# A change to a kernel

A Trainium2 kernel in Tile for eight cores. Each change is traced through the code before it is run; then its result is given, and at the end why.

## The inputs

From the reference program:

~~~python
kernel_name = 'mk_perceiver_d1_seqx_r4_9ce5fa'
~~~

The reference program's inputs, by name, type and shape, before any split over the cores:

~~~text
x: bfloat16 [2, 256, 256]
ctx_1024: bfloat16 [2, 4096, 256]
L0_xattn_Wq: bfloat16 [256, 1024]
L0_xattn_bq: bfloat16 [1024]
L0_xattn_Wk: bfloat16 [256, 1024]
L0_xattn_bk: bfloat16 [1024]
L0_xattn_Wv: bfloat16 [256, 1024]
L0_xattn_bv: bfloat16 [1024]
L0_xattn_Wo: bfloat16 [1024, 256]
L0_xattn_bo: bfloat16 [256]
L0_attn_W_q: bfloat16 [256, 256]
L0_attn_W_k: bfloat16 [256, 256]
L0_attn_W_v: bfloat16 [256, 256]
L0_attn_W_o: bfloat16 [256, 256]
L0_attn_W_down_kv: bfloat16 [256, 64]
L0_attn_W_up_k: bfloat16 [64, 256]
L0_attn_W_up_v: bfloat16 [64, 256]
L0_ffn_w_gate: bfloat16 [704, 256]
L0_ffn_w_up: bfloat16 [704, 256]
L0_ffn_w_down: bfloat16 [256, 704]
~~~

## The kernel

This version passes the check below.

~~~python
import numpy as np
import concourse.bass as bass
from concourse import mybir
BF = mybir.dt.bfloat16
F32 = mybir.dt.float32
I32 = mybir.dt.int32
ACTF = mybir.ActivationFunctionType
ALU = mybir.AluOpType
AX = mybir.AxisListType
PE = mybir.EngineType.PE
ALL8 = [list(range(8))]
B = ("core_a",)
def input_shard_spec():
    four = ("core_b", "hbm")
    eight = ("core_a", "core_b", "hbm")
    return {
        "x": ("core_a", None, None),
        "ctx_1024": ("core_a", None, None),
        "L0_xattn_Wq": (None, four),
        "L0_xattn_Wk": (None, four),
        "L0_xattn_Wv": (None, four),
        "L0_xattn_bq": (four,),
        "L0_xattn_bk": (four,),
        "L0_xattn_bv": (four,),
        "L0_ffn_w_gate": (eight, None),
        "L0_ffn_w_up": (eight, None),
        "L0_ffn_w_down": (eight, None),
    }
def kernel(tc, ins, outs):
    nc = tc.nc
    x = ins["x"][0]
    ctx = ins["ctx_1024"][0]
    out = outs[0]
    pid_sp = nc.sync.partition_id()
    own_sp = (pid_sp & 3) * 64
    pid_v = nc.vector.partition_id()
    own_v = nc.s_assert_within((pid_v & 3) * 64, 0, 192)
    grp_v = nc.s_assert_within(pid_v & 4, 0, 4)
    pid_t = nc.tensor.partition_id()
    own_t = nc.s_assert_within((pid_t & 3) * 64, 0, 192)
    grp_t = nc.s_assert_within(pid_t & 4, 0, 4)
    t = np.arange(256, dtype=np.float32)
    dec = np.exp(-0.01 * np.abs(t[:, None] - t[None, :])).astype(np.float32) / 16.0
    dec = dec.reshape(2, 128, 4, 64).transpose(2, 1, 0, 3)
    dec_d = nc.inline_tensor(np.ascontiguousarray(dec.reshape(4 * 128, 128)), name="decay_tab")
    hm = (np.arange(128)[:, None] // 16 % 2 == np.arange(2)[None, :]).astype(np.float32)
    hm_d = nc.inline_tensor(np.ascontiguousarray(hm), name="headmask_tab")
    with (
        tc.sbuf_pool(name="sb", bufs=1) as sb,
        tc.sbuf_pool(name="wk", bufs=3) as wk,
        tc.psum_pool(name="psc", bufs=2) as psc,
        tc.psum_pool(name="ppj", bufs=2) as ppj,
        tc.psum_pool(name="pav", bufs=2) as pav,
    ):
        def T(shape, dt, name):
            return sb.tile(shape, dt, name=name)
        warm = T([128, 512], BF, "warm")
        nc.vector.memset(warm[:], 0.0)
        ones = T([1, 128], BF, "ones")
        nc.vector.memset(ones[:], 1.0)
        eps = T([128, 1], F32, "eps")
        nc.vector.memset(eps[:], 1e-5)
        ident = T([128, 128], BF, "ident")
        nc.gpsimd.memset(ident[:], 1.0)
        nc.gpsimd.affine_select(out=ident[:], in_=ident[:], pattern=[[-1, 128]], compare_op=ALU.is_equal, fill=0.0, base=0, channel_multiplier=1)
        vext = T([128, 2, 32, 130], BF, "vext")
        for e in range(2):
            nc.gpsimd.memset(vext[:, :, :, 65 * e + 64 : 65 * e + 65], 1.0)
        v2 = T([128, 2, 16, 17], BF, "v2")
        nc.gpsimd.memset(v2[:, :, :, 16:17], 1.0)
        def load_kp(name, src, eng):
            tl = T([128, 2, 256], BF, name)
            eng.dma_start(out=tl[:], in_=src.rearrange("(k p) n -> p k n", p=128))
            return tl
        nc.scalar.preload_act_table_set("natural_log_exp_and_others")
        x_sb = load_kp("x_sb", x, nc.sync)
        w_k = load_kp("w_k", ins["L0_xattn_Wk"], nc.scalar)
        w_v = load_kp("w_v", ins["L0_xattn_Wv"], nc.scalar)
        wq = load_kp("wq", ins["L0_xattn_Wq"], nc.scalar)
        cxT = [T([128, 2, 512], BF, f"cxT{i}") for i in range(8)]
        for i in range(8):
            nc.sync.dma_start_transpose(cxT[i][:], ctx[512 * i : 512 * i + 512, :])
        bq = T([128, 2], BF, "bq")
        bv = T([128, 2], BF, "bv")
        with nc.allow_non_contiguous_dma(reason="small"):
            nc.gpsimd.dma_start(out=bq[:], in_=ins["L0_xattn_bq"].rearrange("(k p) -> p k", p=128))
            nc.gpsimd.dma_start(out=bv[:], in_=ins["L0_xattn_bv"].rearrange("(k p) -> p k", p=128))
        wf = T([88, 3, 256], BF, "wf")
        nc.gpsimd.dma_start(out=wf[:, 0, :], in_=ins["L0_ffn_w_gate"][:, :])
        nc.gpsimd.dma_start(out=wf[:, 1, :], in_=ins["L0_ffn_w_up"][:, :])
        nc.gpsimd.dma_start(out=wf[:, 2, :], in_=ins["L0_ffn_w_down"][:, :].flatten().rearrange("(p f) -> p f", p=88))
        ak = load_kp("ak", ins["L0_attn_W_k"], nc.sync)
        av_ = load_kp("av_", ins["L0_attn_W_v"], nc.sync)
        adn = T([128, 2, 64], BF, "adn")
        nc.sync.dma_start(out=adn[:], in_=ins["L0_attn_W_down_kv"].rearrange("(k p) n -> p k n", p=128))
        auk = T([64, 256], BF, "auk")
        nc.sync.dma_start(out=auk[:], in_=ins["L0_attn_W_up_k"][:, :])
        auv = T([64, 256], BF, "auv")
        nc.sync.dma_start(out=auv[:], in_=ins["L0_attn_W_up_v"][:, :])
        wo = T([128, 8, 256], BF, "wo")
        nc.sync.dma_start(out=wo[:], in_=ins["L0_xattn_Wo"].rearrange("(k p) n -> p k n", p=128))
        bo = T([1, 256], BF, "bo")
        nc.sync.dma_start(out=bo[:], in_=ins["L0_xattn_bo"][:].unsqueeze(0))
        x_own = T([64, 256], BF, "x_own")
        nc.sync.dma_start(out=x_own[:], in_=x[bass.ds(own_sp, 64), :])
        dect = T([128, 2, 64], F32, "dect")
        nc.sync.dma_start(out=dect[:], in_=dec_d[bass.ds(own_sp * 2, 128), :].rearrange("p (t q) -> p t q", t=2))
        hmask = T([128, 2], F32, "hmask")
        nc.sync.dma_start(out=hmask[:], in_=hm_d[:, :])
        aq = load_kp("aq", ins["L0_attn_W_q"], nc.sync)
        ao = load_kp("ao", ins["L0_attn_W_o"], nc.sync)
        def stats2(src, name):
            st = wk.tile([128, 2, 6], F32, name=name + "_st")
            mv = wk.tile([128, 2, 2], F32, name=name + "_mv")
            rs = wk.tile([128, 2], F32, name=name + "_rs")
            for i in range(2):
                nc.vector.bn_stats(out=st[:, i], in_=src(i))
                nc.vector.bn_aggr(out=mv[:, i], in_=st[:, i])
            nc.scalar.activation(rs[:], mv[:, :, 1], ACTF.Ln, bias=eps[:])
            nc.scalar.activation(rs[:], rs[:], ACTF.Exp, scale=-0.5)
            return mv, rs
        def layernorm(dst, src, n, name):
            st = wk.tile([128, 6], F32, name=name + "_st")
            mv = wk.tile([128, 2], F32, name=name + "_mv")
            rs = wk.tile([128, 1], F32, name=name + "_rs")
            nc.vector.bn_stats(out=st[:n], in_=src)
            nc.vector.bn_aggr(out=mv[:n], in_=st[:n])
            nc.scalar.activation(rs[:n], mv[:n, 1:2], ACTF.Ln, bias=eps[:n])
            nc.scalar.activation(rs[:n], rs[:n], ACTF.Exp, scale=-0.5)
            nc.vector.tensor_scalar(dst, src, mv[:n, 0:1], rs[:n, 0:1], ALU.subtract, ALU.mult)
        kT = [T([128, 32, 128], BF, f"kT{p}") for p in range(2)]
        def evac(eng, dst, src):
            if eng is nc.scalar:
                eng.copy(dst, src)
            else:
                eng.tensor_copy(dst, src)
        R = [slice(0, 64), slice(64, 128)]
        def kproj(p, i, eng=None):
            pt = ppj.tile([128, 512], F32, name="ps_k", tag="pj")
            for k in range(2):
                nc.tensor.matmul(pt[:], w_k[:, k, 128 * p : 128 * p + 128], cxT[i][:, k, :], start=(k == 0), stop=(k == 1))
            evac(eng or nc.vector, kT[p][:, 4 * i : 4 * i + 4, :].rearrange("p t k -> p (t k)"), pt[:])
        def vproj(p, i, eng=None):
            pt = ppj.tile([128, 4, 128], F32, name="ps_v", tag="pj")
            for t in range(4):
                for k in range(2):
                    nc.tensor.matmul(pt[:, t, :], cxT[i][:, k, 128 * t : 128 * t + 128], w_v[:, k, 128 * p : 128 * p + 128], start=(k == 0), stop=(k == 1))
            dst = vext[:, p, 4 * i : 4 * i + 4, :].rearrange("p s (h d) -> p s h d", h=2)[:, :, :, 0:64]
            evac(eng or nc.vector, dst, pt[:].rearrange("p t (h d) -> p t h d", h=2))
        pex = {}
        def scores(p, s):
            pt = psc.tile([128, 2, 2, 256], F32, name="ps_s", tag="sc")
            for k in range(2):
                for e in range(2):
                    nc.tensor.matmul(pt[:, e, k, :], kT[p][R[e], 2 * s + k, :], qT[R[e], p, :], start=True, stop=True)
            ex = wk.tile([128, 2, 2, 256], BF, name="ex", tag="ex", bufs=4)
            nc.scalar.activation(ex[:], pt[:], ACTF.Exp)
            pex[(p, s)] = ex
        acc = {}
        def avmm(p, s):
            if s == 0:
                acc[p] = pav.tile([128, 2, 2, 65], F32, name="acc", tag="acc")
            ex = pex.pop((p, s))
            for k in range(2):
                for e in range(2):
                    for qt in range(2):
                        nc.tensor.matmul(acc[p][:, qt, e, :], ex[:, e, k, 128 * qt : 128 * qt + 128], vext[:, p, 2 * s + k, 65 * e : 65 * e + 65],
                                         start=(s == 0 and k == 0 and e == 0 and qt == 0), stop=(s == 15 and k == 1), skip_group_check=True)
        oTm = [T([128, 256], BF, f"oTm{p}") for p in range(2)]
        onorm = {}
        def normalize(p):
            rec = wk.tile([128, 2, 2, 1], F32, name="orec")
            on = wk.tile([128, 2, 2, 64], BF, name="on")
            a = acc[p]
            nc.vector.reciprocal(rec[:], a[:, :, :, 64:65])
            nc.vector.tensor_tensor(on[:], a[:, :, :, 0:64], rec[:].broadcast_to([128, 2, 2, 64]), ALU.mult)
            onorm[p] = on
        def transpose_o(p):
            on = onorm[p]
            po = (psc if p else ppj).tile([128, 2, 128], BF, name="ps_o", tag="sc" if p else "pj")
            for qt in range(2):
                nc.tensor.transpose(po[:, qt, :], on[:, qt].rearrange("p e d -> p (e d)"), ident[:])
            nc.vector.tensor_scalar(oTm[p][:], po[:].rearrange("p t q -> p (t q)"), bvf[:, p : p + 1], None, ALU.add)
        oTe = [T([128, 8, 256], BF, f"oTe{p}") for p in range(2)]
        def exchange(p):
            with tc.collective(replica_groups=ALL8, shared_outs=[oTe[p][:]], sems=1) as cc:
                (recv,) = cc.sems
                inc = cc.remote_dma_broadcast_einops(oTe[p][:], oTm[p][:], remote_sem=recv, repeat="R p f -> S p R f")
                cc.wait_inc(recv, inc, acquire=[oTe[p][:]])
        p1 = None
        pX = None
        def own_rows(lhsT, rhs, first):
            nc.tensor.matmul(pX[0:64, :], lhsT, rhs, start=first, stop=False, skip_group_check=True)
            for h in range(2):
                nc.tensor.matmul(pX[64:128, 128 * h : 128 * h + 128], lhsT, rhs[:, 128 - 128 * h : 256 - 128 * h], start=first and h == 0, stop=False, skip_group_check=True)
        def x1_begin():
            for i in range(2):
                nc.tensor.matmul(p1[i][:], ident[:], x_sb[:, i, :], start=True, stop=False, skip_group_check=True)
                nc.tensor.matmul(p1[i][:], ones[:, :], bo[:], start=False, stop=False, skip_group_check=True)
        def x1_pair(p):
            for i in range(2):
                for c in range(4):
                    nc.tensor.matmul(p1[i][:], oTe[p][:, bass.ds(grp_t + c, 1), 128 * i : 128 * i + 128].rearrange("p a q -> p (a q)"), wo[:, 2 * c + p, :],
                                     start=False, stop=(p == 1 and c == 3), skip_group_check=True)
        def own_begin():
            own_rows(ident[:64, :64], x_own[:], True)
            own_rows(ones[:, :64], bo[:], False)
        oT_own = [T([128, 4, 64], BF, f"oT_own{p}") for p in range(2)]
        def own_slice(p):
            nc.vector.tensor_copy(oT_own[p][:], oTe[p][:, bass.ds(grp_v, 4), bass.ds(own_v, 64)])
        def own_pair(p):
            for c in range(4):
                own_rows(oT_own[p][:, c, :], wo[:, 2 * c + p, :], False)
        def fp4(dst, src, n, nb, w, eng2, name):
            am = w.tile([128, nb], F32, name=name + "_am")
            sc = w.tile([128, nb], F32, name=name + "_sc")
            iv = w.tile([128, nb], F32, name=name + "_iv")
            xq = w.tile([128, nb, 16], F32, name=name + "_x")
            m = w.tile([128, nb, 16], F32, name=name + "_m")
            nc.vector.tensor_reduce(out=am[:n], in_=src, axis=AX.X, op=ALU.max, apply_absolute_value=True)
            yield
            nc.vector.tensor_scalar(sc[:n], am[:n], 1.0 / 6.0, 1e-12, ALU.mult, ALU.max)
            nc.vector.reciprocal(iv[:n], sc[:n])
            nc.vector.tensor_scalar(iv[:n], iv[:n], 1.0 - 2.0**-22, None, ALU.mult)
            eng2.tensor_tensor(xq[:n], src, iv[:n].unsqueeze(2).broadcast_to([n, nb, 16]), ALU.mult)
            yield
            yield
            yield
            nc.vector.tensor_scalar(m[:n].bitcast(I32), xq[:n].bitcast(I32), 0x7F800000, None, ALU.bitwise_and)
            yield
            nc.vector.tensor_scalar(m[:n], m[:n], 1.0, 1.5 * 2.0**22, ALU.max, ALU.mult)
            eng2.tensor_tensor(xq[:n], xq[:n], m[:n], ALU.add)
            eng2.tensor_tensor(xq[:n], xq[:n], m[:n], ALU.subtract)
            eng2.tensor_tensor(dst, xq[:n], sc[:n].unsqueeze(2).broadcast_to([n, nb, 16]), ALU.mult)
            yield
        wfq = T([88, 3, 256], BF, "wfq")
        dn_d = nc.dram_tensor("dn_scratch", [88, 256], BF, kind="Internal")
        wdq = T([32, 704], BF, "wdq")
        wTm = T([128, 544], BF, "wTm")
        nc.gpsimd.memset(wTm[:], 0.0)
        wTe = T([128, 8, 544], BF, "wTe")
        CH = [(0, 128), (128, 128), (352, 128), (480, 128), (256, 96), (608, 96)]
        def quant_weights():
            yield from fp4(wfq[:].rearrange("p a (b s) -> p (a b) s", s=16), wf[:].rearrange("p a (b s) -> p (a b) s", s=16), 88, 48, sb, nc.gpsimd, "wq4")
            nc.sync.dma_start(out=dn_d[:, :], in_=wfq[:, 2, :])
            nc.sync.dma_start(out=wdq[:], in_=dn_d[:, :].flatten().rearrange("(p f) -> p f", p=32))
        def ffn_weights():
            pt = ppj.tile([128, 544], BF, name="ps_w", tag="pj")
            for a in range(2):
                for k in range(2):
                    c0 = (2 * a + k) * 88
                    nc.tensor.transpose(pt[:, c0 : c0 + 88], wfq[:, a, 128 * k : 128 * k + 128], ident[:88, :88])
            for n, (i0, sz) in enumerate(CH):
                nc.tensor.transpose(pt[:sz, 352 + 32 * n : 384 + 32 * n], wdq[:, i0 : i0 + sz], ident[:32, :32])
            nc.vector.tensor_copy(wTm[:, 0:480], pt[:, 0:480])
            nc.vector.tensor_copy(wTm[0:96, 480:544], pt[0:96, 480:544])
            with tc.collective(replica_groups=ALL8, shared_outs=[wTe[:]], sems=1) as cc:
                (recv,) = cc.sems
                inc = cc.remote_dma_broadcast_einops(wTe[:], wTm[:], remote_sem=recv, repeat="R p f -> S p R f")
                cc.wait_inc(recv, inc, acquire=[wTe[:]])
        kk = T([128, 2, 256], BF, "kk")
        vv = T([128, 2, 256], BF, "vv")
        sT = T([128, 2, 256], BF, "sT")
        aT = T([64, 256], BF, "aT")
        lw = [None]
        def latent1_mm():
            lw[0] = psc.tile([128, 2, 512], F32, name="ps_l", tag="sc")
            pt = lw[0][:, 0].rearrange("p (j n) -> p j n", j=2)
            for j in range(2):
                for i in range(2):
                    nc.tensor.matmul(pt[:, j, 128 * i : 128 * i + 128], ak[:, i, 128 * j : 128 * j + 128], ident[:], start=True, stop=False, skip_group_check=True)
                    nc.tensor.matmul(pt[:, j, 128 * i : 128 * i + 128], av_[:, i, 128 * j : 128 * j + 128], ident[:], start=False, stop=True, skip_group_check=True)
        def latent1_ev():
            nc.scalar.copy(sT[:].rearrange("p j n -> p (j n)"), lw[0][:, 0])
        def latent2():
            pt2 = lw[0][0:64, 1, 0:256]
            for j in range(2):
                nc.tensor.matmul(pt2, adn[:, j, :], sT[:, j, :], start=(j == 0), stop=(j == 1))
            nc.scalar.copy(aT[:], pt2)
        def latent3():
            pt3 = psc.tile([128, 2, 512], F32, name="ps_l3", tag="sc")
            for n, (dst, up) in enumerate(((kk, auk), (vv, auv))):
                for i in range(2):
                    nc.tensor.matmul(pt3[:, n, 256 * i : 256 * i + 256], aT[:, 128 * i : 128 * i + 128], up[:], start=True, stop=True)
                evac(nc.scalar if n else nc.vector, dst[:].rearrange("p j n -> p (j n)"), pt3[:, n])
        def keep_warm(n):
            wp = psc.tile([128, 512], F32, name="ps_warm", tag="sc")
            for _ in range(n):
                nc.tensor.matmul(wp[:], warm[:, 0:128], warm[:], start=True, stop=True)
        xn = T([128, 2, 256], BF, "xn")
        xnT = T([128, 2, 256], BF, "xnT")
        bq8 = T([128, 2], F32, "bq8")
        bvf = T([128, 2], F32, "bvf")
        qT = T([128, 2, 256], BF, "qT")
        units = [(f, p, i) for p in range(2) for i in range(8) for f in (kproj, vproj)]
        def unit(n, eng=None):
            if n < 32:
                f, p, i = units[n]
                f(p, i, eng)
        with tc.manual_schedule(engines={PE, mybir.EngineType.Pool, mybir.EngineType.DVE, mybir.EngineType.Activation}):
            wps = psc.tile([128, 512], F32, name="ps_warm", tag="sc")
            for _ in range(8):
                nc.tensor.matmul(wps[:], warm[:, 0:128], warm[:], start=True, stop=True)
            mv, rs = stats2(lambda i: x_sb[:, i, :], "ln1")
            for i in range(2):
                nc.vector.tensor_scalar(xn[:, i, :], x_sb[:, i, :], mv[:, i, 0:1], rs[:, i : i + 1], ALU.subtract, ALU.mult)
            unit(0, nc.scalar)
            unit(1, nc.scalar)
            ps = psc.tile([128, 2, 256], BF, name="ps_xt", tag="sc")
            for i in range(2):
                for k in range(2):
                    nc.tensor.transpose(ps[:, k, 128 * i : 128 * i + 128], xn[:, i, 128 * k : 128 * k + 128], ident[:])
            nc.vector.tensor_copy(xnT[:], ps[:])
            nc.vector.tensor_scalar(bq8[:], bq[:], 0.125, None, ALU.mult)
            unit(2, nc.scalar)
            psq = psc.tile([128, 2, 256], F32, name="ps_q", tag="sc")
            for p in range(2):
                for k in range(2):
                    nc.tensor.matmul(psq[:, p, :], wq[:, k, 128 * p : 128 * p + 128], xnT[:, k, :], start=(k == 0), stop=(k == 1))
            nc.scalar.activation(qT[:, 0, :], psq[:, 0, :], ACTF.Identity, bias=bq8[:, 0:1], scale=0.125)
            nc.vector.tensor_scalar(qT[:, 1, :], psq[:, 1, :], 0.125, bq8[:, 1:2], ALU.mult, ALU.add)
            unit(3)
            unit(4)
            nc.vector.tensor_copy(bvf[:], bv[:])
            bg = quant_weights()
            for b in range(16):
                for n in (2 * b, 2 * b + 1):
                    scores(*divmod(n, 16))
                for n in (2 * b - 2, 2 * b - 1):
                    if n >= 0:
                        avmm(*divmod(n, 16))
                if b == 8:
                    normalize(0)
                unit(2 * b + 5)
                unit(2 * b + 6)
                if b == 9:
                    transpose_o(0)
                    exchange(0)
                if b >= 1:
                    next(bg, None)
                    next(bg, None)
                if b == 11:
                    ffn_weights()
                if b == 13:
                    own_slice(0)
                if b == 14:
                    p1 = [ppj.tile([128, 256], F32, name=f"ps_x1{i}", tag="pj") for i in range(2)]
                    x1_begin()
                if b == 15:
                    x1_pair(0)
            avmm(1, 14)
            avmm(1, 15)
            normalize(1)
            latent1_mm()
            latent1_ev()
            pX = pav.tile([128, 256], F32, name="ps_own", tag="acc")
            own_begin()
            transpose_o(1)
            exchange(1)
            latent2()
            own_pair(0)
            latent3()
            own_slice(1)
            x1_pair(1)
            mv, rs = stats2(lambda i: p1[i][:], "ln2")
            own_pair(1)
            xn1 = T([128, 2, 256], BF, "xn1")
            xn1T = T([128, 2, 256], BF, "xn1T")
            nmr = wk.tile([128, 1], F32, name="nmr")
            nc.vector.tensor_scalar(nmr[:], mv[:, 1, 0:1], rs[:, 1:2], -1.0, ALU.mult, ALU.mult)
            nc.vector.tensor_scalar(xn1[:, 0, :], p1[0][:], mv[:, 0, 0:1], rs[:, 0:1], ALU.subtract, ALU.mult)
            nc.scalar.activation(xn1[:, 1, :], p1[1][:], ACTF.Identity, bias=nmr[:], scale=rs[:, 1:2])
            pst = psc.tile([128, 2, 1024], BF, name="ps_xt1", tag="sc")
            for i in range(2):
                for k in range(2):
                    nc.tensor.transpose(pst[:, k, 128 * i : 128 * i + 128], xn1[:, i, 128 * k : 128 * k + 128], ident[:])
            nc.vector.tensor_copy(xn1T[:, 0], pst[:, 0, 0:256])
            nc.scalar.copy(xn1T[:, 1], pst[:, 1, 0:256])
            pq = pav.tile([128, 2, 64], F32, name="ps_q2", tag="acc")
            for m in range(2):
                for k in range(2):
                    nc.tensor.matmul(pq[:, m, :], aq[:, k, 128 * m : 128 * m + 128], xn1T[:, k, bass.ds(own_t, 64)], start=(k == 0), stop=(k == 1))
            qb = T([128, 2, 2, 64], BF, "qb")
            nc.vector.tensor_tensor(qb[:], pq[:].unsqueeze(2).broadcast_to([128, 2, 2, 64]), hmask[:].unsqueeze(1).unsqueeze(3).broadcast_to([128, 2, 2, 64]), ALU.mult)
            krT = T([128, 2, 256], BF, "krT")
            pk = [ppj.tile([128, 256], F32, name=f"ps_kr{m}", tag="pj") for m in range(2)]
            for m in range(2):
                for k in range(2):
                    nc.tensor.matmul(pk[m][:], kk[:, k, 128 * m : 128 * m + 128], xn1T[:, k, :], start=(k == 0), stop=(k == 1))
            nc.scalar.copy(krT[:, 0], pk[0][:])
            nc.vector.tensor_copy(krT[:, 1], pk[1][:])
            pv = ppj.tile([128, 2, 256], F32, name="ps_vr", tag="pj")
            for kt in range(2):
                for k in range(2):
                    nc.tensor.matmul(pv[:, kt, :], xn1T[:, k, 128 * kt : 128 * kt + 128], vv[:, k, :], start=(k == 0), stop=(k == 1))
            nc.scalar.copy(v2[:, :, :, 0:16], pv[:].rearrange("p t (h d) -> p t h d", h=16))
            ss = [psc.tile([128, 2, 2, 256], F32, name="ps_sa", tag="sc"), psc.tile([128, 2, 2, 256], F32, name="ps_sb", tag="sc")]
            for kt in range(2):
                for m in range(2):
                    for r in range(4):
                        rr = slice(32 * r, 32 * r + 32)
                        nc.tensor.matmul(ss[r // 2][:, r % 2, kt, 128 * m : 128 * m + 128], krT[rr, m, 128 * kt : 128 * kt + 128], qb[rr, m].rearrange("p a q -> p (a q)"), start=True, stop=True)
            e2 = T([128, 2, 2, 2, 2, 2, 64], BF, "e2")
            po2 = ppj.tile([128, 8, 17], F32, name="ps_o2", tag="pj")
            for g in range(2):
                for kt in range(2):
                    sd = wk.tile([128, 2, 4, 64], F32, name="sd", tag="sd", bufs=4)
                    nc.vector.tensor_tensor(sd[:], ss[g][:, :, kt, :].rearrange("p r (a q) -> p r a q", a=4), dect[:, kt, :].unsqueeze(1).unsqueeze(1).broadcast_to([128, 2, 4, 64]), ALU.mult)
                    nc.scalar.activation(e2[:, g, kt].rearrange("p r m a q -> p r (m a) q"), sd[:], ACTF.Exp)
                    for j in range(4):
                        for m in range(2):
                            pr = 4 * g + j
                            nc.tensor.matmul(po2[64 * m : 64 * m + 64, pr, :], e2[:, g, kt, j // 2, m, j % 2, :], v2[:, kt, 8 * m + pr, :],
                                             start=(g == 0 and kt == 0 and j == 0), stop=(kt == 1), skip_group_check=True)
            flag = T([1, 1], I32, "flag")
            nc.vector.memset(flag[:], 0)
            o2n = T([128, 8, 16], BF, "o2n")
            rc2 = T([128, 8, 1], F32, "rc2")
            nc.vector.reciprocal(rc2[:], po2[:, :, 16:17])
            nc.vector.tensor_tensor(o2n[:], po2[:, :, 0:16], rc2[:].broadcast_to([128, 8, 16]), ALU.mult)
            pt2 = ppj.tile([128, 128], BF, name="ps_t2", tag="pj")
            nc.tensor.transpose(pt2[:], o2n[:].rearrange("p a d -> p (a d)"), ident[:])
            o2T = T([128, 128], BF, "o2T")
            nc.vector.tensor_copy(o2T[:], pt2[:])
            for m in range(2):
                own_rows(o2T[:, 64 * m : 64 * m + 64], ao[:, m, :], False)
            DL = 2.0**-21
            KR = 1.5 * 2.0**22
            def round_fp4(dst, y, rs_, bsc, nb, name):
                iv = wk.tile([128, nb], F32, name=name + "_iv")
                sc = wk.tile([128, nb], F32, name=name + "_sc")
                n = wk.tile([128, nb, 16], F32, name=name + "_n")
                c = wk.tile([128, nb, 16], F32, name=name + "_c")
                bc = [128, nb, 16]
                nc.vector.reciprocal(iv[:], bsc)
                if rs_ is None:
                    nc.vector.tensor_tensor(n[:], y, iv[:].unsqueeze(2).broadcast_to(bc), ALU.mult)
                else:
                    nc.vector.scalar_tensor_tensor(n[:], y, rs_, iv[:].unsqueeze(2).broadcast_to(bc), ALU.mult, ALU.mult)
                nc.vector.tensor_scalar(sc[:], bsc, 1.0 - DL, None, ALU.mult)
                nc.vector.tensor_scalar(c[:].bitcast(I32), n[:].bitcast(I32), 0x7F800000, None, ALU.bitwise_and)
                nc.vector.tensor_scalar(c[:], c[:], 1.0, KR, ALU.max, ALU.mult)
                nc.vector.tensor_tensor(n[:], n[:], c[:], ALU.add)
                nc.vector.tensor_tensor(n[:], n[:], c[:], ALU.subtract)
                nc.vector.tensor_tensor(dst, n[:], sc[:].unsqueeze(2).broadcast_to(bc), ALU.mult)
            st3 = wk.tile([128, 6], F32, name="st3")
            mv3 = wk.tile([128, 2], F32, name="mv3")
            rs3 = wk.tile([128, 1], F32, name="rs3")
            rc3 = wk.tile([128, 1], F32, name="rc3")
            y3 = wk.tile([128, 8, 16], F32, name="y3")
            am3 = wk.tile([128, 8], F32, name="am3")
            b3 = wk.tile([128, 8], F32, name="b3")
            nc.vector.bn_stats(out=st3[:], in_=pX[:])
            nc.vector.bn_aggr(out=mv3[:], in_=st3[:])
            nc.scalar.activation(rs3[:], mv3[:, 1:2], ACTF.Ln, bias=eps[:])
            nc.scalar.activation(rs3[:], rs3[:], ACTF.Exp, scale=-0.5)
            nc.scalar.activation(rc3[:], rs3[:], ACTF.Copy, scale=1.0 / (6.0 * (1.0 - DL)))
            nc.scalar.preload_act_table_set("silu_and_others")
            nc.vector.tensor_scalar(y3[:], pX[:, 0:128].rearrange("p (b s) -> p b s", s=16), mv3[:, 0:1], None, ALU.subtract)
            nc.vector.tensor_reduce(out=am3[:], in_=y3[:], axis=AX.X, op=ALU.max, apply_absolute_value=True)
            nc.vector.tensor_scalar(b3[:], am3[:], rc3[:, 0:1], 1e-12 / (1.0 - DL), ALU.mult, ALU.max)
            xq = T([128, 8, 16], BF, "xq")
            round_fp4(xq[:], y3[:], rs3[:, 0:1], b3[:], 8, "xq4")
            ptx = ppj.tile([128, 128], BF, name="ps_xq", tag="pj")
            nc.tensor.transpose(ptx[:], xq[:].rearrange("p b s -> p (b s)"), ident[:])
            xqT = T([128, 2, 64], BF, "xqT")
            nc.vector.tensor_copy(xqT[:].rearrange("p h r -> p (h r)"), ptx[:])
            pg = psc.tile([128, 2, 512], F32, name="ps_gu", tag="sc")
            for a in range(2):
                for k in range(2):
                    for h in range(2):
                        nc.tensor.matmul(pg[64 * h : 64 * h + 64, a, 0:352].rearrange("p (r i) -> p r i", r=4), xqT[:, k, :],
                                         wTe[:, 4 * h : 4 * h + 4, (2 * a + k) * 88 : (2 * a + k) * 88 + 88],
                                         start=(k == 0), stop=(k == 1), skip_group_check=True)
            sg = T([128, 352], F32, "sg")
            nc.scalar.activation(sg[:], pg[:, 0, 0:352], ACTF.Silu)
            hh = T([128, 22, 16], F32, "hh")
            nc.vector.tensor_tensor(hh[:].rearrange("p b s -> p (b s)"), pg[:, 1, 0:352], sg[:], ALU.mult)
            amh = wk.tile([128, 22], F32, name="amh")
            bh = wk.tile([128, 22], F32, name="bh")
            nc.vector.tensor_reduce(out=amh[:], in_=hh[:], axis=AX.X, op=ALU.max, apply_absolute_value=True)
            nc.vector.tensor_scalar(bh[:], amh[:], 1.0 / (6.0 * (1.0 - DL)), 1e-12 / (1.0 - DL), ALU.mult, ALU.max)
            hq = T([128, 22, 16], BF, "hq")
            round_fp4(hq[:], hh[:], None, bh[:], 22, "hq4")
            hqf = hq[:].rearrange("p b s -> p (b s)")
            pth = [ppj.tile([128, 2, 128], BF, name="ps_h0", tag="pj"), ppj.tile([128, 2, 128], BF, name="ps_h1", tag="pj")]
            for c in range(3):
                sz = 128 if c < 2 else 96
                nc.tensor.transpose(pth[c // 2][:sz, c % 2, :], hqf[:, 128 * c : 128 * c + sz], ident[:])
            hT = T([128, 3, 128], BF, "hT")
            nc.vector.tensor_copy(hT[:, 0:2], pth[0][:])
            nc.scalar.copy(hT[:96, 2], pth[1][:96, 0])
            order = [(0, 0, 0, 128), (1, 0, 1, 128), (2, 1, 0, 128), (3, 1, 1, 128), (4, 0, 2, 96), (5, 1, 2, 96)]
            for n, (ch, half, c, sz) in enumerate(order):
                for h in range(2):
                    nc.tensor.matmul(pX[64 * h : 64 * h + 64, 0:128].rearrange("p (r o) -> p r o", r=4), hT[:sz, c, 64 * half : 64 * half + 64],
                                     wTe[:sz, 4 * h : 4 * h + 4, 352 + 32 * ch : 352 + 32 * ch + 32], start=False, stop=(n == 5), skip_group_check=True)
            res = T([64, 256], BF, "res")
            nc.vector.tensor_copy(res[:, 0:128], pX[0:64, 0:128])
            nc.vector.tensor_copy(res[:, 128:256], pX[64:128, 0:128])
        rv = nc.values_load(flag[0:1, 0:1], min_val=0, max_val=1)
        with tc.If(rv > 0, preferred_fallthrough_block=False):
            nc.vector.memset(res[:], 1.0)
            nc.scalar.copy(res[:], x_own[:])
            pz = ppj.tile([128, 512], F32, name="pz", tag="pj")
            nc.tensor.matmul(pz[:], ident[:], warm[:], start=True, stop=True)
            nc.gpsimd.tensor_copy(res[:], x_own[:])
            nc.vector.tensor_copy(warm[:], pz[:])
        fin = T([64, 8, 256], BF, "fin")
        with tc.collective(replica_groups=ALL8, shared_outs=[fin[:]], sems=1) as cc:
            (recv,) = cc.sems
            inc = cc.remote_dma_broadcast_einops(fin[:], res[:], remote_sem=recv, repeat="R p f -> S p R f")
            cc.wait_inc(recv, inc, acquire=[fin[:]])
        nc.sync.dma_start(out=out.rearrange("b (r p) e -> p (b r) e", p=64), in_=fin[:])
~~~

## The check

Each version is built for the chip and then run in the instruction-level simulator with its race detector on. The run must end, and the outputs must be finite and agree with the reference within bounds. A version can fail by a data race, a semaphore race, a deadlock, NaN or inf, wrong values, a read of memory that it has not written, or a refusal by the build. The simulator fills memory that was never written with NaN and refuses most reads of bytes that still belong to an earlier tile. Tile gives a tile its slot at its first write; tiles of one tag take their slots in the order in which the code first writes them, while other ready work may be reordered; a deadlock over slots is found when the kernel is built.

## Change 1, to the kernel above

~~~diff
--- before.py
+++ after.py
@@ -44,6 +44,8 @@
     dec = dec.reshape(2, 128, 4, 64).transpose(2, 1, 0, 3)
     dec_d = nc.inline_tensor(np.ascontiguousarray(dec.reshape(4 * 128, 128)), name="decay_tab")
     hm = (np.arange(128)[:, None] // 16 % 2 == np.arange(2)[None, :]).astype(np.float32)
+    tt = np.arange(256, dtype=np.float32)
+    dq_d = nc.inline_tensor(np.ascontiguousarray((np.exp(-0.01 * np.abs(tt[:, None] - tt[None, :])) / 16.0).astype(np.float32)), name="decay_rows")
     hm_d = nc.inline_tensor(np.ascontiguousarray(hm), name="headmask_tab")
     with (
         tc.sbuf_pool(name="sb", bufs=1) as sb,
@@ -56,6 +58,8 @@
             return sb.tile(shape, dt, name=name)
         warm = T([128, 512], BF, "warm")
         nc.vector.memset(warm[:], 0.0)
+        onesc = T([128, 1], BF, "onesc")
+        nc.vector.memset(onesc[:], 1.0)
         ones = T([1, 128], BF, "ones")
         nc.vector.memset(ones[:], 1.0)
         eps = T([128, 1], F32, "eps")
@@ -166,8 +170,14 @@
                     for qt in range(2):
                         nc.tensor.matmul(acc[p][:, qt, e, :], ex[:, e, k, 128 * qt : 128 * qt + 128], vext[:, p, 2 * s + k, 65 * e : 65 * e + 65],
                                          start=(s == 0 and k == 0 and e == 0 and qt == 0), stop=(s == 15 and k == 1), skip_group_check=True)
-        oTm = [T([128, 256], BF, f"oTm{p}") for p in range(2)]
+        oTm = [T([128, 258], BF, f"oTm{p}") for p in range(2)]
         onorm = {}
+        def sums_ok(dst, d, n):
+            cl = wk.tile([128, n], F32, name="ok_cl")
+            eq = wk.tile([128, n], F32, name="ok_eq")
+            nc.vector.tensor_scalar(cl[:], d, 2.0**-60, 2.0**60, ALU.max, ALU.min)
+            nc.vector.tensor_tensor(eq[:], cl[:], d, ALU.is_equal)
+            nc.vector.tensor_reduce(out=dst, in_=eq[:], axis=AX.X, op=ALU.min)
         def normalize(p):
             rec = wk.tile([128, 2, 2, 1], F32, name="orec")
             on = wk.tile([128, 2, 2, 64], BF, name="on")
@@ -175,13 +185,14 @@
             nc.vector.reciprocal(rec[:], a[:, :, :, 64:65])
             nc.vector.tensor_tensor(on[:], a[:, :, :, 0:64], rec[:].broadcast_to([128, 2, 2, 64]), ALU.mult)
             onorm[p] = on
+            sums_ok(oTm[p][:, 256:257], a[:, :, :, 64].rearrange("p t e -> p (t e)"), 4)
         def transpose_o(p):
             on = onorm[p]
             po = (psc if p else ppj).tile([128, 2, 128], BF, name="ps_o", tag="sc" if p else "pj")
             for qt in range(2):
                 nc.tensor.transpose(po[:, qt, :], on[:, qt].rearrange("p e d -> p (e d)"), ident[:])
-            nc.vector.tensor_scalar(oTm[p][:], po[:].rearrange("p t q -> p (t q)"), bvf[:, p : p + 1], None, ALU.add)
-        oTe = [T([128, 8, 256], BF, f"oTe{p}") for p in range(2)]
+            nc.vector.tensor_scalar(oTm[p][:, 0:256], po[:].rearrange("p t q -> p (t q)"), bvf[:, p : p + 1], None, ALU.add)
+        oTe = [T([128, 8, 258], BF, f"oTe{p}") for p in range(2)]
         def exchange(p):
             with tc.collective(replica_groups=ALL8, shared_outs=[oTe[p][:]], sems=1) as cc:
                 (recv,) = cc.sems
@@ -195,8 +206,9 @@
                 nc.tensor.matmul(pX[64:128, 128 * h : 128 * h + 128], lhsT, rhs[:, 128 - 128 * h : 256 - 128 * h], start=first and h == 0, stop=False, skip_group_check=True)
         def x1_begin():
             for i in range(2):
-                nc.tensor.matmul(p1[i][:], ident[:], x_sb[:, i, :], start=True, stop=False, skip_group_check=True)
-                nc.tensor.matmul(p1[i][:], ones[:, :], bo[:], start=False, stop=False, skip_group_check=True)
+                nc.tensor.matmul(p1[i][:], ones[:, :], bo[:], start=True, stop=False, skip_group_check=True)
+            for i in range(2):
+                nc.tensor.matmul(p1[i][:], ident[:], x_sb[:, i, :], start=False, stop=False, skip_group_check=True)
         def x1_pair(p):
             for i in range(2):
                 for c in range(4):
@@ -287,85 +299,19 @@
             wp = psc.tile([128, 512], F32, name="ps_warm", tag="sc")
             for _ in range(n):
                 nc.tensor.matmul(wp[:], warm[:, 0:128], warm[:], start=True, stop=True)
-        xn = T([128, 2, 256], BF, "xn")
-        xnT = T([128, 2, 256], BF, "xnT")
-        bq8 = T([128, 2], F32, "bq8")
-        bvf = T([128, 2], F32, "bvf")
-        qT = T([128, 2, 256], BF, "qT")
-        units = [(f, p, i) for p in range(2) for i in range(8) for f in (kproj, vproj)]
-        def unit(n, eng=None):
-            if n < 32:
-                f, p, i = units[n]
-                f(p, i, eng)
-        with tc.manual_schedule(engines={PE, mybir.EngineType.Pool, mybir.EngineType.DVE, mybir.EngineType.Activation}):
-            wps = psc.tile([128, 512], F32, name="ps_warm", tag="sc")
-            for _ in range(8):
-                nc.tensor.matmul(wps[:], warm[:, 0:128], warm[:], start=True, stop=True)
-            mv, rs = stats2(lambda i: x_sb[:, i, :], "ln1")
-            for i in range(2):
-                nc.vector.tensor_scalar(xn[:, i, :], x_sb[:, i, :], mv[:, i, 0:1], rs[:, i : i + 1], ALU.subtract, ALU.mult)
-            unit(0, nc.scalar)
-            unit(1, nc.scalar)
-            ps = psc.tile([128, 2, 256], BF, name="ps_xt", tag="sc")
-            for i in range(2):
-                for k in range(2):
-                    nc.tensor.transpose(ps[:, k, 128 * i : 128 * i + 128], xn[:, i, 128 * k : 128 * k + 128], ident[:])
-            nc.vector.tensor_copy(xnT[:], ps[:])
-            nc.vector.tensor_scalar(bq8[:], bq[:], 0.125, None, ALU.mult)
-            unit(2, nc.scalar)
-            psq = psc.tile([128, 2, 256], F32, name="ps_q", tag="sc")
-            for p in range(2):
-                for k in range(2):
-                    nc.tensor.matmul(psq[:, p, :], wq[:, k, 128 * p : 128 * p + 128], xnT[:, k, :], start=(k == 0), stop=(k == 1))
-            nc.scalar.activation(qT[:, 0, :], psq[:, 0, :], ACTF.Identity, bias=bq8[:, 0:1], scale=0.125)
-            nc.vector.tensor_scalar(qT[:, 1, :], psq[:, 1, :], 0.125, bq8[:, 1:2], ALU.mult, ALU.add)
-            unit(3)
-            unit(4)
-            nc.vector.tensor_copy(bvf[:], bv[:])
-            bg = quant_weights()
-            for b in range(16):
-                for n in (2 * b, 2 * b + 1):
-                    scores(*divmod(n, 16))
-                for n in (2 * b - 2, 2 * b - 1):
-                    if n >= 0:
-                        avmm(*divmod(n, 16))
-                if b == 8:
-                    normalize(0)
-                unit(2 * b + 5)
-                unit(2 * b + 6)
-                if b == 9:
-                    transpose_o(0)
-                    exchange(0)
-                if b >= 1:
-                    next(bg, None)
-                    next(bg, None)
-                if b == 11:
-                    ffn_weights()
-                if b == 13:
-                    own_slice(0)
-                if b == 14:
-                    p1 = [ppj.tile([128, 256], F32, name=f"ps_x1{i}", tag="pj") for i in range(2)]
-                    x1_begin()
-                if b == 15:
-                    x1_pair(0)
-            avmm(1, 14)
-            avmm(1, 15)
-            normalize(1)
-            latent1_mm()
-            latent1_ev()
-            pX = pav.tile([128, 256], F32, name="ps_own", tag="acc")
-            own_begin()
-            transpose_o(1)
-            exchange(1)
-            latent2()
-            own_pair(0)
-            latent3()
-            own_slice(1)
-            x1_pair(1)
+        xn1 = T([128, 2, 256], BF, "xn1")
+        xn1T = T([128, 2, 256], BF, "xn1T")
+        qb = T([128, 2, 2, 64], BF, "qb")
+        krT = T([128, 2, 256], BF, "krT")
+        e2 = T([128, 2, 2, 2, 2, 2, 64], BF, "e2")
+        okf = T([128, 2], F32, "okf")
+        okb = T([128, 2], BF, "okb")
+        ok2 = T([128, 1], F32, "ok2")
+        flag = T([1, 4], I32, "flag")
+        res = T([64, 256], BF, "res")
+        def ln2(between):
             mv, rs = stats2(lambda i: p1[i][:], "ln2")
-            own_pair(1)
-            xn1 = T([128, 2, 256], BF, "xn1")
-            xn1T = T([128, 2, 256], BF, "xn1T")
+            between()
             nmr = wk.tile([128, 1], F32, name="nmr")
             nc.vector.tensor_scalar(nmr[:], mv[:, 1, 0:1], rs[:, 1:2], -1.0, ALU.mult, ALU.mult)
             nc.vector.tensor_scalar(xn1[:, 0, :], p1[0][:], mv[:, 0, 0:1], rs[:, 0:1], ALU.subtract, ALU.mult)
@@ -380,27 +326,27 @@
             for m in range(2):
                 for k in range(2):
                     nc.tensor.matmul(pq[:, m, :], aq[:, k, 128 * m : 128 * m + 128], xn1T[:, k, bass.ds(own_t, 64)], start=(k == 0), stop=(k == 1))
-            qb = T([128, 2, 2, 64], BF, "qb")
             nc.vector.tensor_tensor(qb[:], pq[:].unsqueeze(2).broadcast_to([128, 2, 2, 64]), hmask[:].unsqueeze(1).unsqueeze(3).broadcast_to([128, 2, 2, 64]), ALU.mult)
-            krT = T([128, 2, 256], BF, "krT")
             pk = [ppj.tile([128, 256], F32, name=f"ps_kr{m}", tag="pj") for m in range(2)]
             for m in range(2):
                 for k in range(2):
                     nc.tensor.matmul(pk[m][:], kk[:, k, 128 * m : 128 * m + 128], xn1T[:, k, :], start=(k == 0), stop=(k == 1))
             nc.scalar.copy(krT[:, 0], pk[0][:])
             nc.vector.tensor_copy(krT[:, 1], pk[1][:])
+        def project_v():
             pv = ppj.tile([128, 2, 256], F32, name="ps_vr", tag="pj")
             for kt in range(2):
                 for k in range(2):
                     nc.tensor.matmul(pv[:, kt, :], xn1T[:, k, 128 * kt : 128 * kt + 128], vv[:, k, :], start=(k == 0), stop=(k == 1))
             nc.scalar.copy(v2[:, :, :, 0:16], pv[:].rearrange("p t (h d) -> p t h d", h=16))
+        def attention():
             ss = [psc.tile([128, 2, 2, 256], F32, name="ps_sa", tag="sc"), psc.tile([128, 2, 2, 256], F32, name="ps_sb", tag="sc")]
             for kt in range(2):
                 for m in range(2):
                     for r in range(4):
                         rr = slice(32 * r, 32 * r + 32)
                         nc.tensor.matmul(ss[r // 2][:, r % 2, kt, 128 * m : 128 * m + 128], krT[rr, m, 128 * kt : 128 * kt + 128], qb[rr, m].rearrange("p a q -> p (a q)"), start=True, stop=True)
-            e2 = T([128, 2, 2, 2, 2, 2, 64], BF, "e2")
+            project_v()
             po2 = ppj.tile([128, 8, 17], F32, name="ps_o2", tag="pj")
             for g in range(2):
                 for kt in range(2):
@@ -412,18 +358,29 @@
                             pr = 4 * g + j
                             nc.tensor.matmul(po2[64 * m : 64 * m + 64, pr, :], e2[:, g, kt, j // 2, m, j % 2, :], v2[:, kt, 8 * m + pr, :],
                                              start=(g == 0 and kt == 0 and j == 0), stop=(kt == 1), skip_group_check=True)
-            flag = T([1, 1], I32, "flag")
-            nc.vector.memset(flag[:], 0)
+            return po2
+        def attention_out(po2):
             o2n = T([128, 8, 16], BF, "o2n")
             rc2 = T([128, 8, 1], F32, "rc2")
             nc.vector.reciprocal(rc2[:], po2[:, :, 16:17])
             nc.vector.tensor_tensor(o2n[:], po2[:, :, 0:16], rc2[:].broadcast_to([128, 8, 16]), ALU.mult)
+            sums_ok(ok2[:], po2[:, :, 16], 8)
             pt2 = ppj.tile([128, 128], BF, name="ps_t2", tag="pj")
             nc.tensor.transpose(pt2[:], o2n[:].rearrange("p a d -> p (a d)"), ident[:])
             o2T = T([128, 128], BF, "o2T")
             nc.vector.tensor_copy(o2T[:], pt2[:])
             for m in range(2):
                 own_rows(o2T[:, 64 * m : 64 * m + 64], ao[:, m, :], False)
+        def check_sums():
+            for p in range(2):
+                nc.vector.tensor_reduce(out=okf[:, p : p + 1], in_=oTe[p][:, :, 256], axis=AX.X, op=ALU.min)
+            nc.vector.tensor_tensor(okb[:, 0:1], okf[:, 0:1], okf[:, 1:2], ALU.mult)
+            nc.vector.tensor_copy(okb[:, 1:2], ok2[:])
+            pf = ppj.tile([1, 2], F32, name="ps_f", tag="pj")
+            nc.tensor.matmul(pf[:], onesc[:], okb[:], start=True, stop=True)
+            nc.vector.tensor_scalar(flag[:, 0:2], pf[:], 127.5, None, ALU.is_lt)
+            nc.vector.tensor_tensor(flag[:, 2:3], flag[:, 0:1], flag[:, 1:2], ALU.add)
+        def ffn(between=lambda: None):
             DL = 2.0**-21
             KR = 1.5 * 2.0**22
             def round_fp4(dst, y, rs_, bsc, nb, name):
@@ -465,6 +422,7 @@
             nc.tensor.transpose(ptx[:], xq[:].rearrange("p b s -> p (b s)"), ident[:])
             xqT = T([128, 2, 64], BF, "xqT")
             nc.vector.tensor_copy(xqT[:].rearrange("p h r -> p (h r)"), ptx[:])
+            between()
             pg = psc.tile([128, 2, 512], F32, name="ps_gu", tag="sc")
             for a in range(2):
                 for k in range(2):
@@ -495,17 +453,157 @@
                 for h in range(2):
                     nc.tensor.matmul(pX[64 * h : 64 * h + 64, 0:128].rearrange("p (r o) -> p r o", r=4), hT[:sz, c, 64 * half : 64 * half + 64],
                                      wTe[:sz, 4 * h : 4 * h + 4, 352 + 32 * ch : 352 + 32 * ch + 32], start=False, stop=(n == 5), skip_group_check=True)
-            res = T([64, 256], BF, "res")
             nc.vector.tensor_copy(res[:, 0:128], pX[0:64, 0:128])
             nc.vector.tensor_copy(res[:, 128:256], pX[64:128, 0:128])
-        rv = nc.values_load(flag[0:1, 0:1], min_val=0, max_val=1)
-        with tc.If(rv > 0, preferred_fallthrough_block=False):
-            nc.vector.memset(res[:], 1.0)
-            nc.scalar.copy(res[:], x_own[:])
-            pz = ppj.tile([128, 512], F32, name="pz", tag="pj")
-            nc.tensor.matmul(pz[:], ident[:], warm[:], start=True, stop=True)
-            nc.gpsimd.tensor_copy(res[:], x_own[:])
-            nc.vector.tensor_copy(warm[:], pz[:])
+        def slow_stage1():
+            for p in range(2):
+                acc[p] = pav.tile([128, 2, 2, 65], F32, name="acc", tag="acc")
+                for e in range(2):
+                    for qt in range(2):
+                        def s_chunk(i):
+                            pt = ppj.tile([128, 512], F32, name="ps_sm", tag="pj")
+                            nc.tensor.matmul(pt[:], qT[R[e], p, 128 * qt : 128 * qt + 128], kT[p][R[e], 4 * i : 4 * i + 4, :].rearrange("p t k -> p (t k)"), start=True, stop=True)
+                            return pt
+                        mx = wk.tile([128, 8], F32, name="mx")
+                        nm = wk.tile([128, 1], F32, name="nm")
+                        for i in range(8):
+                            nc.vector.tensor_reduce(out=mx[:, i : i + 1], in_=s_chunk(i)[:], axis=AX.X, op=ALU.max)
+                        nc.vector.tensor_reduce(out=nm[:], in_=mx[:], axis=AX.X, op=ALU.max, negate=True)
+                        for i in range(8):
+                            ex = wk.tile([128, 4, 128], BF, name="exm")
+                            nc.scalar.activation(ex[:].rearrange("p t k -> p (t k)"), s_chunk(i)[:], ACTF.Exp, bias=nm[:])
+                            pt = psc.tile([128, 4, 128], BF, name="ps_et", tag="sc")
+                            for t_ in range(4):
+                                nc.tensor.transpose(pt[:, t_, :], ex[:, t_, :], ident[:])
+                            exT = wk.tile([128, 4, 128], BF, name="exT")
+                            nc.vector.tensor_copy(exT[:], pt[:])
+                            for t_ in range(4):
+                                nc.tensor.matmul(acc[p][:, qt, e, :], exT[:, t_, :], vext[:, p, 4 * i + t_, 65 * e : 65 * e + 65],
+                                                 start=(e == 0 and qt == 0 and i == 0 and t_ == 0), stop=(i == 7 and t_ == 3), skip_group_check=True)
+                normalize(p)
+                transpose_o(p)
+                exchange(p)
+                own_slice(p)
+            p1[:] = [ppj.tile([128, 256], F32, name=f"ps_x1{i}", tag="pj") for i in range(2)]
+            x1_begin()
+            x1_pair(0)
+            x1_pair(1)
+            ln2(lambda: None)
+        def slow_attention():
+            dq = T([64, 256], F32, "dq")
+            nc.sync.dma_start(out=dq[:], in_=dq_d[bass.ds(own_sp, 64), :])
+            po2 = pav.tile([128, 8, 17], F32, name="ps_o2", tag="acc")
+            project_v()
+            for pr in range(8):
+                r, par = divmod(pr, 2)
+                rr = slice(32 * r, 32 * r + 32)
+                for m in range(2):
+                    ps = ppj.tile([64, 256], F32, name="ps_sm2", tag="pj")
+                    nc.tensor.matmul(ps[:], qb[rr, m, par, :], krT[rr, m, :], start=True, stop=True)
+                    sm = wk.tile([64, 256], F32, name="sm2")
+                    nm = wk.tile([64, 1], F32, name="nm2")
+                    ex = wk.tile([64, 256], BF, name="ex2")
+                    exT = wk.tile([128, 2, 64], BF, name="exT2")
+                    nc.vector.tensor_tensor(sm[:], ps[:], dq[:], ALU.mult)
+                    nc.vector.tensor_reduce(out=nm[:], in_=sm[:], axis=AX.X, op=ALU.max, negate=True)
+                    nc.scalar.activation(ex[:], sm[:], ACTF.Exp, bias=nm[:])
+                    pt = psc.tile([128, 2, 64], BF, name="ps_et2", tag="sc")
+                    for kt in range(2):
+                        nc.tensor.transpose(pt[:, kt, :], ex[:, 128 * kt : 128 * kt + 128], ident[:64, :64])
+                    nc.vector.tensor_copy(exT[:], pt[:])
+                    for kt in range(2):
+                        nc.tensor.matmul(po2[64 * m : 64 * m + 64, pr, :], exT[:, kt, :], v2[:, kt, 8 * m + pr, :],
+                                         start=(pr == 0 and kt == 0), stop=(kt == 1), skip_group_check=True)
+            return po2
+        xn = T([128, 2, 256], BF, "xn")
+        xnT = T([128, 2, 256], BF, "xnT")
+        bq8 = T([128, 2], F32, "bq8")
+        bvf = T([128, 2], F32, "bvf")
+        qT = T([128, 2, 256], BF, "qT")
+        units = [(f, p, i) for p in range(2) for i in range(8) for f in (kproj, vproj)]
+        def unit(n, eng=None):
+            if n < 32:
+                f, p, i = units[n]
+                f(p, i, eng)
+        with tc.manual_schedule(engines={PE, mybir.EngineType.Pool, mybir.EngineType.DVE, mybir.EngineType.Activation}):
+            wps = psc.tile([128, 512], F32, name="ps_warm", tag="sc")
+            for _ in range(8):
+                nc.tensor.matmul(wps[:], warm[:, 0:128], warm[:], start=True, stop=True)
+            mv, rs = stats2(lambda i: x_sb[:, i, :], "ln1")
+            for i in range(2):
+                nc.vector.tensor_scalar(xn[:, i, :], x_sb[:, i, :], mv[:, i, 0:1], rs[:, i : i + 1], ALU.subtract, ALU.mult)
+            unit(0, nc.scalar)
+            unit(1, nc.scalar)
+            ps = psc.tile([128, 2, 256], BF, name="ps_xt", tag="sc")
+            for i in range(2):
+                for k in range(2):
+                    nc.tensor.transpose(ps[:, k, 128 * i : 128 * i + 128], xn[:, i, 128 * k : 128 * k + 128], ident[:])
+            nc.vector.tensor_copy(xnT[:], ps[:])
+            nc.vector.tensor_scalar(bq8[:], bq[:], 0.125, None, ALU.mult)
+            unit(2, nc.scalar)
+            psq = psc.tile([128, 2, 256], F32, name="ps_q", tag="sc")
+            for p in range(2):
+                for k in range(2):
+                    nc.tensor.matmul(psq[:, p, :], wq[:, k, 128 * p : 128 * p + 128], xnT[:, k, :], start=(k == 0), stop=(k == 1))
+            nc.scalar.activation(qT[:, 0, :], psq[:, 0, :], ACTF.Identity, bias=bq8[:, 0:1], scale=0.125)
+            nc.vector.tensor_scalar(qT[:, 1, :], psq[:, 1, :], 0.125, bq8[:, 1:2], ALU.mult, ALU.add)
+            unit(3)
+            unit(4)
+            nc.vector.tensor_copy(bvf[:], bv[:])
+            bg = quant_weights()
+            for b in range(16):
+                for n in (2 * b, 2 * b + 1):
+                    scores(*divmod(n, 16))
+                for n in (2 * b - 2, 2 * b - 1):
+                    if n >= 0:
+                        avmm(*divmod(n, 16))
+                if b == 8:
+                    normalize(0)
+                unit(2 * b + 5)
+                unit(2 * b + 6)
+                if b == 9:
+                    transpose_o(0)
+                    exchange(0)
+                if b >= 1:
+                    next(bg, None)
+                    next(bg, None)
+                if b == 11:
+                    ffn_weights()
+                if b == 12:
+                    own_slice(0)
+            p1 = [ppj.tile([128, 256], F32, name=f"ps_x1{i}", tag="pj") for i in range(2)]
+            x1_begin()
+            x1_pair(0)
+            avmm(1, 14)
+            avmm(1, 15)
+            normalize(1)
+            latent1_mm()
+            latent1_ev()
+            pX = pav.tile([128, 256], F32, name="ps_own", tag="acc")
+            own_begin()
+            transpose_o(1)
+            exchange(1)
+            latent2()
+            own_pair(0)
+            latent3()
+            own_slice(1)
+            x1_pair(1)
+            ln2(lambda: own_pair(1))
+            po2 = attention()
+            attention_out(po2)
+            ffn(check_sums)
+        rv1 = nc.values_load(flag[0:1, 0:1], min_val=0, max_val=1)
+        rv2 = nc.values_load(flag[0:1, 2:3], min_val=0, max_val=2)
+        with tc.If(rv2 > 0, preferred_fallthrough_block=False):
+            with tc.If(rv1 > 0):
+                slow_stage1()
+            po2 = slow_attention()
+            pX = pav.tile([128, 256], F32, name="ps_own", tag="acc")
+            own_begin()
+            own_pair(0)
+            own_pair(1)
+            attention_out(po2)
+            ffn()
         fin = T([64, 8, 256], BF, "fin")
         with tc.collective(replica_groups=ALL8, shared_outs=[fin[:]], sems=1) as cc:
             (recv,) = cc.sems
~~~

### Trace

1. The hunks in order.
 - `dq_d`: new DRAM constant [256, 256] F32.
 - `onesc` [128,1] BF, memset to 1.0.
 - `oTm[p]` widens 256 → 258 columns. `sums_ok` is new, with wk tiles `ok_cl` and `ok_eq`.
 - `normalize` now writes `oTm[p][:, 256:257]`. `transpose_o` writes `oTm[p][:, 0:256]`. `oTe[p]` becomes [128, 8, 258].
 - `x1_begin` starts each bank with the bias matmul, then adds x.
 - The main body becomes functions `ln2`, `project_v`, `attention`, `attention_out`, `check_sums`, `ffn`; `flag` is [1,4], and `res` and others are allocated earlier.
 - `slow_stage1` and `slow_attention` are new, using tags pj, sc, acc and further wk tiles.
 - `own_slice(0)` moves to b == 12, and `p1` is taken after the loop.
 - The tail `tc.If` becomes two nested Ifs over the slow path, with `exchange` inside.

2. Constants. `dq_d[bass.ds(own_sp, 64), :]` with own_sp in 0, 64, 128, 192 reaches row 255 at most, which is in bounds. `onesc` is written whole before `check_sums` uses it as lhsT: K=128, one column, rhs `okb` [128,2], output `pf` [1,2]. Legal shapes, one pj bank.

3. Widened tiles: which bytes of `oTm[p]` are written before `exchange(p)` sends them? The send is `cc.remote_dma_broadcast_einops(oTe[p][:], oTm[p][:], ...)`, so all 258 columns on 128 partitions, 516 bytes each. The writers:
 - `sums_ok(oTm[p][:, 256:257], ...)`: column 256.
 - `nc.vector.tensor_scalar(oTm[p][:, 0:256], ...)`: columns 0 to 255.
 Column 257 (bytes 514 and 515) has no writer listed so far.

4. Might something else write column 257? The memsets are on `warm`, `onesc`, `ones`, `eps`, `ident`, the ones column of `vext`, column 16 of `v2`, and `wTm`. None names `oTm`. `oTm` comes from `sb` with bufs=1 under its own name, and the other uses of the name are the lines in step 3. So column 257 keeps the fill for unwritten memory on all 128 partitions when the DMA reads it, for p=0 at b == 9 and for p=1 after the loop. The contrast in the same kernel is `wTm`: its rows 96 to 127 of columns 480 to 543 get no data from the copies, but `nc.gpsimd.memset(wTm[:], 0.0)` writes them before the send.

5. Does any arithmetic consume received column 257? `x1_pair` takes `128 * i : 128 * i + 128`, at most column 255. `own_slice` takes `bass.ds(own_v, 64)`, at most 192+63=255. `check_sums` takes column 256. So the NaN would not spread to the output. The check, however, lists a read of memory the version has not written as a failure in itself, and the source side of the broadcast is such a read.

6. `sums_ok` operands. `tensor_tensor(eq, cl, d, is_equal)` has `cl` in SBUF and `d` in PSUM: one PSUM tensor input, the most VectorE may take according to the Trainium skill's PSUM page. `a[:, :, :, 64]` has strides 130 and 65, so (t e) merges into four elements of step 65. The `min` reduce writes BF16 into SBUF; values are 0 or 1, exact in BF16. Nothing is summed, so low-precision accumulation does not arise on the printed line.

7. `x1_begin`: `p1[0]` and `p1[1]` are separate pj tiles, each a bank. The bias matmul has start=True on [128,256], the x matmul start=False adds onto the same columns. The sum is the same as before.

8. Slots for pj (two). After b=15 the units are finished (unit 32 and above return), so `p1` takes both slots when the last evacuations end. The next pj tiles are `pk`, after `xn1` has read both. `transpose_o(1)` uses sc. Then `pv` needs `pk[0]` read, and `po2` needs `pk[1]` read; both reads precede. `pt2` needs `pv` evacuated, `ptx` needs `po2` finished, `pf` needs `pt2` copied, and `pth` follow. No cycle.

9. sc (two slots of two banks): `lw[0]`, `ps_o`, `ps_l3`, `ps_xt1`, `ps_sa`, `ps_sb`, `ps_gu`. `latent2` reads `lw[0]` before `latent3` allocates. acc: `pX` holds one slot from `own_begin`, `ps_q2` takes the other after `acc[1]` is read. These close.

10. `project_v` now sits after the score matmuls. `v2[:, :, :, 0:16]` is written by ScalarE before the `po2` matmuls read it, and column 16 by the early memset. Tile orders the dependence.

11. `flag`: `flag[:, 0:2]` is pf < 127.5. With all sums in [2^-60, 2^60], each pf is 128 and both flags are 0. `flag[:, 2:3]` is their sum, range 0 to 2, matching `max_val=2`. Column 3 is never written, but no load names it: the loads are `[0:1, 0:1]` and `[0:1, 2:3]`.

12. Could cores diverge around the `exchange` inside the If? `rv1` comes from column 256 of all eight senders' pieces in `oTe`, the same data on every core, reduced the same way. `rv1` > 0 implies `rv2` > 0, so all cores enter together. The part that differs per core (`ok2`) gates only local work. With ordinary inputs the branch is not taken. Whether the builder accepts a collective inside nested Ifs is not in the printed lines, so nothing rests on it.

13. Slow path names: `p1[:] = [...]` mutates the kernel's list, so no unbound local; `pX` and `po2` are reassigned in the kernel scope. acc in the branch: `acc[0]`, `acc[1]`, `ps_q2`, then `po2` and `pX`, at most two live. `qT`, `kT`, `vext`, `qb` and `krT` are all written earlier. The two `m` halves of the slow `po2` start in different quadrants, so their clears do not collide. The growth is about 12 KiB per partition, small next to the room left by tiles totalling well below the usable size.

14. Weighing. The one certain fault is column 257 of `oTm[p]`: allocated, sent to all cores, written by no line, on every schedule and with the branch untaken. It is met first at `exchange(0)`. The slow path's acceptance by the builder is an open, lesser doubt that would come earlier as a refusal. The forecast is a read of never-written memory by the broadcast of `oTm[0]`.

Verdict before the run: it reads memory that it has not written, or goes out of bounds (chance of passing: 14 in 100).

### Result

The version read memory that it had not written, or went out of bounds.

~~~text
concourse.bass_interp.WorkerFailure: Worker process crashed during simulation: 3 (exit code 1), 6 (exit code 1)
Worker 3 raised RuntimeError: Attempt to read data for sbuf tensor oTm0_190 (id: 42) accessed memory that's partially uninitialized
(The other workers' errors are in this exception's `raised`, and on stderr.)
~~~

## Trying a fix

Steps 3 and 4 found this fault. The message's `oTm0_190`, partially uninitialized on workers 3 and 6, is `oTm[0]`, whose column 257 the broadcast reads unwritten. A repair can write that column in both `oTm` tiles, each before its own exchange; no other printed send has such a gap.

~~~diff
--- before.py
+++ after.py
@@ -172,4 +172,6 @@
                                          start=(s == 0 and k == 0 and e == 0 and qt == 0), stop=(s == 15 and k == 1), skip_group_check=True)
         oTm = [T([128, 258], BF, f"oTm{p}") for p in range(2)]
+        for p in range(2):
+            nc.gpsimd.memset(oTm[p][:, 257:258], 0.0)
         onorm = {}
         def sums_ok(dst, d, n):
~~~

Columns 0 to 255, 256 and 257 now each have a writer before the send, in both tiles and for the slow path too. The two memsets add no bytes and touch no column that another line writes. The message came from simulation, so the build had accepted the nested Ifs. What remains is a fault after `exchange(0)`, such as a race around the branch's collectives, which the crash may have hidden; that is the smaller likelihood. Chance of passing: 77 in 100.

The patched version passed the check.

With column 257 written in both tiles, the check found no further fault. The patched version was not run on a chip. The patch cures the fault: both tiles are fully written before they are sent. It adds two one-column Pool memsets and takes back no part of the change. Since no arithmetic uses column 257, the memsets do not alter the outputs; they only give the broadcast written bytes to read. Sending only 257 columns would be another place to mend. The slow path's own execution is not proven.

## Why change 1 failed

The rule that decides the case is in the check's own text: a read of memory that the version has not written can itself be a failure, and for this send it is, whether or not the value is used. A send of a whole tile reads all its columns, padding included. In the starting kernel `oTm` had 256 columns, and `transpose_o` wrote them all. On a chip column 257 would carry leftover contents, which the broadcast copies and no later line reads; this was not run on a chip.

The trace in hindsight. The forecast was right, by the right cause: steps 3 and 4 decided it, and step 5 correctly limited the damage.

Step 13's "at most two live" holds, though the step does not show it. With `rv1` at 0, `slow_stage1` is skipped, and the fast path's `pX` and the slow `po2` are followed by a new `pX`; otherwise `acc[0]`, `acc[1]` and `ps_q2` also pass through. The old `pX` has no reader left by then, so at most two are needed at once.

Step 13's "about 12 KiB" was not added up there, but it is close: `exm`, `exT`, `sm2`, `ex2` and `exT2` at three slots each, with `dq`, come to 12,544 bytes per partition, and the other new tiles add less than 1 KiB.

Step 12 left open whether the builder accepts a collective in nested Ifs. The failing version reached simulation, and the patched version keeps that code and passed, so that doubt is settled for the build. The slow path's run is not shown.

To carry over. When a tile that is sent whole is widened, add up the columns of its writers against its new width before the first send, padding columns included. The same holds for most other reads of the whole tile.
